# A change to a kernel

A Trainium2 kernel in raw Bass. Each change is traced through the code before it is run; then its result is given, and at the end why.

## The inputs

From the reference program:

~~~python
kernel_name = 'mk_flamingo_gated_d1_seqx_r4_9f9e9b'
~~~

The reference program's inputs, by name, type and shape:

~~~text
x: float32 [4, 1024, 256]
ctx_1024: float32 [4, 154, 256]
g_xattn: float32 [1]
g_ffn: float32 [1]
L0_xattn_Wq: float32 [256, 256]
L0_xattn_bq: float32 [256]
L0_xattn_Wk: float32 [256, 256]
L0_xattn_bk: float32 [256]
L0_xattn_Wv: float32 [256, 256]
L0_xattn_bv: float32 [256]
L0_xattn_Wo: float32 [256, 256]
L0_xattn_bo: float32 [256]
L0_ffn_W1: float32 [256, 1024]
L0_ffn_b1: float32 [1024]
L0_ffn_A1: float32 [3, 256, 8]
L0_ffn_B1: float32 [3, 8, 1024]
L0_ffn_R1: float32 [256, 3]
L0_ffn_W2: float32 [1024, 256]
L0_ffn_b2: float32 [256]
L0_ffn_A2: float32 [3, 1024, 8]
L0_ffn_B2: float32 [3, 8, 256]
L0_ffn_R2: float32 [1024, 3]
~~~

## The kernel

This version passes the check below. Parts that the changes do not touch are left out, as marked.

~~~python
from contextlib import ExitStack
import numpy as np
import concourse.bass as bass
from concourse import mybir
F32 = mybir.dt.float32
F32R = mybir.dt.float32r
ACT = mybir.ActivationFunctionType
ALU = mybir.AluOpType
AX = mybir.AxisListType
B, T, E, S, H = 4, 1024, 256, 154, 16
D = E // H
HID, NE, R = 1024, 3, 8
P = 128
CH = 512
UB = T // CH
TT = CH // P
FT = E // P
HT = HID // P
NG = H // 2
NQ = H // 4
SR = S - P
# ... lines 22 to 24 left out
HR = 64
KM = 6
# ... lines 27 to 31 left out
        self.sem, self.per = sem, per
    def at(self, n, k=None):
        return self.per * n + (self.per if k is None else k)
def build(nc, x, ctx_in, wq, wkv, wo, w1, w2, a1, lora, tables, turns, out):
    with ExitStack() as stack:
        def sb(name, shape, dt=F32):
            return stack.enter_context(nc.sbuf_tensor(name, shape, dt))
        def count(name, per):
            return Count(stack.enter_context(nc.semaphore(name)), per)
        x_ln = sb("x_ln", [P, TT, E])
        x1 = sb("x1", [P, 2, TT, E])
        xn = sb("xn", [P, TT, E])
# ... lines 44 to 50 left out
        qT = sb("qT", [P, NG, CH], F32R)
# ... lines 52 to 62 left out
        wkv_sb = sb("wkv_sb", [P, FT, 2 * E])
        wo_hi, wo_lo = (sb(f"wo_{n}", [P, 2, E], F32R) for n in ("hi", "lo"))
        a1_sb = sb("a1_sb", [P, FT, 32])
        w1_hi, w1_lo = (sb(f"w1_{n}", [P, FT, HID], F32R) for n in ("hi", "lo"))
# ... lines 67 to 78 stand in the diff
        ident_r = sb("ident_r", [P, P], F32R)
# ... lines 80 to 100 left out
        def cols(n):
# ... lines 102 to 116 stand in the diff
                        psF[:, 2, :], psX[:, 2, :], psX[:, 3, :], psX[:, 0, :])[m]
            return psF[:, (m + 1) % 3, :]
# ... lines 119 to 126 left out
        ctx_loaded = count("ctx_loaded", 32)
        tab_loaded = count("tab_loaded", 16)
        wkv_loaded = count("wkv_loaded", 16)
        w_loaded = {n: count(f"{n}_loaded", 16) for n in ("wq", "wo", "w1", "w2a", "w2b", "lora1", "lora2")}
        a1_loaded = count("a1_loaded", 16)
        w_hi = {n: count(f"{n}_hi", 1) for n in w_loaded}
        w_lo = {n: count(f"{n}_lo", 1) for n in w_loaded}
        const_p = count("const_p", 1)
        const_v = count("const_v", 1)
        gate_ready = count("gate_ready", 1)
        gbo_ready = count("gbo_ready", 1)
        ln1_stat, ln1_agg = count("ln1_stat", TT), count("ln1_agg", TT)
        ln1_eps, ln1_rstd, ln1_out = count("ln1_eps", 1), count("ln1_rstd", 2), count("ln1_out", TT)
# ... lines 140 to 146 left out
        q_ps, q_prod, q_rot = count("q_ps", 2), count("q_prod", 4), count("q_rot", 2)
# ... lines 148 to 153 left out
        sc_ps, sc_exp = count("sc_ps", 10), count("sc_exp", 10)
        pv_ps, pv_t = count("pv_ps", NQ), count("pv_t", NQ)
# ... lines 156 to 162 left out
        g2_c, g2_v, g2_e = count("g2_c", TT), count("g2_v", 16), count("g2_e", 2)
# ... lines 164 to 173 stand in the diff
        flat_h = heads_t[:, :, :, :].rearrange("p a b c -> p (a b c)")
# ... lines 175 to 178 left out
        ident_0 = q7[:, 128:256]
        ctx_0 = probs_r[:, 3, :].rearrange("p (a e) -> p a e", a=2)
# ... lines 181 to 185 left out
        def low_args(n):
            hi, lo = halves[n]
            if n in ("lora1", "lora2"):
                return dict(out=lo, in0=staged[n][64:LR, :], in1=hi[64:LR, :].bitcast(F32), op=ALU.subtract)
# ... lines 190 to 208 stand in the diff
            stage("lora2", lora[:, HID:HID + E])
            def rows_of_queries(c):
                for s in range(2):
                    sp.wait_ge(q_hi.sem, q_hi.at(c, s + 1))
                    sp.dma_start(q_dst(0, s), probs[:, 4 + s, :]).then_inc(q_rows.sem, 16)
                sp.dma_start(qT[KM::HR, :, :].bitcast(F32), zero[:, :].bitcast(F32)).then_inc(q_rows.sem, 16)
# ... lines 215 to 226 stand in the diff
            stage("w2a", w2[:, 0:n_w2])
# ... lines 228 to 236 stand in the diff
            nc.gpsimd.memset(ident_0, 0.0).then_inc(const_p.sem, 1)
            pool.wait_ge(const_p.sem, 1)
            nc.gpsimd.affine_select(out=ident_0, in_=ident_0, compare_op=ALU.not_equal, fill=1.0,
                                    base=0, pattern=[[-1, P]], channel_multiplier=1).then_inc(const_p.sem, 1)
            nc.gpsimd.memset(half[:, :], -0.5).then_inc(const_p.sem, 1)
            nc.gpsimd.memset(eps[:, :], EPS)
            nc.gpsimd.memset(zs[:, :, :].bitcast(F32), 0.0).then_inc(const_p.sem, 1)
# ... lines 244 to 249 stand in the diff
                nc.gpsimd.tensor_scalar(ln_n[:, which, :], ln_m[:, which, :, 0], -1.0, None,
                                        ALU.mult).then_inc(eps_s.sem, 1)
                pool.wait_ge(eps_s.sem, eps_s.at(c))
                nc.gpsimd.tensor_tensor(ln_r[:, which, :], ln_v[:, which, :], half[:, :],
                                        ALU.pow).then_inc(out_s.sem, 1)
                pool.wait_ge(out_s.sem, out_s.at(c, 1))
                nc.gpsimd.tensor_tensor(ln_b[:, which, :], ln_n[:, which, :], ln_r[:, which, :],
                                        ALU.mult).then_inc(out_s.sem, 1)
# ... lines 258 to 262 left out
            def stage_low(n):
                pool.wait_ge(w_hi[n].sem, 1)
                nc.gpsimd.tensor_tensor(**low_args(n)).then_inc(w_lo[n].sem, 1)
            def step(b, u, first=False, last=False):
# ... lines 267 to 279 stand in the diff
            rstd(0, ln1_agg, ln1_eps, ln1_rstd, 0)
            nc.gpsimd.memset(zero[:, :].bitcast(F32), 0.0)
            nc.gpsimd.memset(qT[:, :, :].bitcast(F32), 0.0).then_inc(q_zero.sem, 1)
# ... lines 283 to 293 left out
        def _(act):
            def copy(out_ap, in_ap, **kw):
                return nc.scalar.activation(out_ap, in_ap, ACT.Copy, **kw)
            def stage_high(n):
                act.wait_ge(w_loaded[n].sem, 16)
                copy(halves[n][0], staged[n]).then_inc(w_hi[n].sem, 1)
            def heads_high(c, f2):
                act.wait_ge(o_back.sem, o_back.at(c, f2 + 1))
                copy(oT_hi[:, f2, :], o_t[:, f2, 1, :]).then_inc(o_hi.sem, 1)
            def store(b, u, e):
                act.wait_ge(y_out.sem, y_out.at(e))
# ... lines 305 to 312 stand in the diff
                    act.wait_ge(stored.sem, stored.at(c - 2))
                else:
                    n = "wo" if u else "lora1"
                    act.wait_ge(w_lo[n].sem, 1)
                act.dma_start(x1[:, u], x_d[b, u]).then_inc(x1_loaded[u].sem, 16)
            def load_ctx(b, c):
                act.wait_ge(ln1_out.sem, ln1_out.at(c + 1))
                act.dma_start(ctx_sb[:, 0, :], ctx_in[b, 0:P]).then_inc(ctx_loaded.sem, 16)
# ... lines 321 to 324 left out
            def x2T_high(d, bank=2):
                for f in range(FT):
                    act.wait_ge(x2T_ps.sem, x2T_ps.at(d, f + 1))
                    copy(xT_hi[:, f, :], psX[:, bank + f, :]).then_inc(x2T_hi_s.sem, 1)
            def ctx_copy(b):
                act.wait_ge(ctxT_ps.sem, ctxT_ps.at(b))
                copy(ctxT[:, :, :], psF[:, CTX_BANK[b > 0], 0:2 * S].rearrange("p (f s) -> p f s", f=FT)).then_inc(ctxT_s.sem, 1)
            def normalise(which, src, c, rstd, done, free, tiles=range(TT)):
                act.wait_ge(rstd.sem, rstd.at(c))
                if free is not None:
                    act.wait_ge(free[0].sem, free[0].at(free[1]))
# ... lines 336 to 354 stand in the diff
                for s in range(2):
                    act.wait_ge(q_rot.sem, q_rot.at(c, s + 1))
                    copy(qh[:, s, :], q_c[:, s, :]).then_inc(q_hi.sem, 1)
# ... lines 358 to 378 left out
            def gate1_copy(d):
                act.wait_ge(z1T_ps.sem, z1T_ps.at(d))
                copy(zT[:, :], psO[0:LR, :]).then_inc(z1T_s.sem, 1)
            def step(b, u, first=False, second=False, last=False):
# ... lines 383 to 385 left out
                if full and not last:
                    load(b + u, 1 - u, c + 1)
# ... lines 388 to 399 stand in the diff
                    gate2_copy(e, 0)
# ... lines 401 to 407 left out
                if not first:
                    gate1_exp(d)
                    gate1_copy(d)
                    for m in range(HT):
# ... lines 412 to 415 left out
                                store(b - 1, u, e)
# ... lines 417 to 425 stand in the diff
                    load_ctx(b + 1, c)
                if first:
                    for n in ("w2b", "lora2"):
                        act.wait_ge(w_lo[n].sem, 1)
                for i, (kind, n) in enumerate(SCORE_STEPS):
                    act.wait_ge(sc_ps.sem, sc_ps.at(c, i + 1))
                    if kind == "rest":
                        dst = probs_r[:, n:n + 2, :]
                    else:
                        dst = probs[:, n % 8:n % 8 + 2, :]
                        if n >= 8:
                            act.wait_ge(pv_ps.sem, pv_ps.at(c, n // 4 - 1))
                    nc.scalar.activation(dst, psX[:, 2 * (i % 2):2 * (i % 2) + 2, :], ACT.Exp).then_inc(sc_exp.sem, 1)
                    if i == 2 and not last:
# ... lines 440 to 454 stand in the diff
            step(0, 1, second=True)
# ... lines 456 to 480 left out
        def _(dve):
# ... lines 482 to 490 left out
            def ln1_stats(c):
                dve.wait_ge(x_loaded.sem, x_loaded.at(c))
                tile_stats(0, x_ln, ln1_stat, range(TT))
                aggregate(0, c, ln1_stat, ln1_agg)
# ... lines 495 to 537 left out
            def xT_split(c):
                dve.wait_ge(xT_ps.sem, xT_ps.at(c))
                V.tensor_copy(xT_hi[:, 1, :], psF[:, 2, :]).then_inc(xT_hi_v.sem, 1)
                for f, hi_s in enumerate((xT_hi_a, xT_hi_v)):
                    dve.wait_ge(hi_s.sem, hi_s.at(c))
                    V.tensor_tensor(xT_lo[:, f, :], psF[:, 1 + f, :], xT_hi[:, f, :].bitcast(F32),
                                    ALU.subtract).then_inc(xT_lo_s.sem, 1)
            def x2T_low(d, bank=2):
                for f in range(FT):
                    dve.wait_ge(x2T_hi_s.sem, x2T_hi_s.at(d, f + 1))
                    V.tensor_tensor(xT_lo[:, f, :], psX[:, bank + f, :], xT_hi[:, f, :].bitcast(F32),
                                    ALU.subtract).then_inc(x2T_lo_s.sem, 1)
            def q_products(c, u):
                dve.wait_ge(turn_loaded.sem, turn_loaded.at(u))
# ... lines 552 to 558 stand in the diff
                for s, op in enumerate((ALU.subtract, ALU.add)):
                    V.tensor_tensor(q_c[:, s, :], q_c[:, s, :], q_s[:, s, :], op).then_inc(q_rot.sem, 1)
            def q_low(c, parts=range(2)):
                for s in parts:
                    dve.wait_ge(q_hi.sem, q_hi.at(c, s + 1))
                    V.tensor_tensor(ql[:, s, :], q_c[:, s, :], qh[:, s, :].bitcast(F32), ALU.subtract).then_inc(q_lo.sem, 1)
            def values_bias(b):
                dve.wait_ge(v_ps.sem, v_ps.at(b))
                V.tensor_tensor(v_sb[:, :, 0:D], psF[:, 2, 0:E].rearrange("p (h d) -> p h d", d=D),
                                bv_b.rearrange("p (h d) -> p h d", d=D), ALU.add).then_inc(v_evac.sem, 1)
                for j in range(4):
                    q = slice(32 * j, 32 * j + SR)
                    V.tensor_tensor(vr_sb[q, :, 32 * j:32 * j + D],
# ... lines 572 to 608 stand in the diff
                                       in1=h_hi[:, m, :].bitcast(F32), op0=ALU.max,
                                       op1=ALU.subtract).then_inc(w1_lo_s.sem, 1)
# ... lines 611 to 645 left out
            def head_low(c, f2):
                dve.wait_ge(o_hi.sem, o_hi.at(c, f2 + 1))
                V.tensor_tensor(oT_lo[:, f2, :], o_t[:, f2, 1, :], oT_hi[:, f2, :].bitcast(F32),
                                ALU.subtract).then_inc(o_lo.sem, 1)
# ... lines 650 to 661 left out
            def step(b, u, first=False, second=False, last=False):
                c = 2 * b + u
                d, e = c - 1, c - 2
# ... lines 665 to 675 stand in the diff
                    head_blocks(d, 2)
                    head_blocks(d, 3)
# ... lines 678 to 696 stand in the diff
                    gates2(e, 0)
# ... lines 698 to 703 stand in the diff
                if full:
# ... lines 705 to 717 left out
                    gates2(e, 1)
# ... lines 719 to 726 stand in the diff
                        finish(e, u, 2)
# ... lines 728 to 739 left out
                V.tensor_scalar(max_f[:, 1, :], psO[0:H // 2, :], -1.0, None, ALU.mult).then_inc(maxT_s[1].sem, 1)
                if not last:
                    xT_split(c + 1)
                if first:
                    dve.wait_ge(w_lo["w2a"].sem, 1)
                head_blocks(c, 0)
# ... lines 746 to 773 stand in the diff
            step(0, 1, second=True)
# ... lines 775 to 814 left out
        def _(pe):
            mm = nc.tensor.matmul
            ident = ident_r[:, :].bitcast(F32)
            def tokens(k):
                return slice(P * k, P * k + P)
# ... lines 820 to 825 left out
            def transpose_x2(d, bank=2):
                for n, k in enumerate((0, 2, 1, 3)):
                    done = ln2_out_v if k >= 2 else ln2_out_a
# ... lines 829 to 833 left out
            def ctx_transposed(b, src):
                pe.wait_ge(ctx_loaded.sem, ctx_loaded.at(b))
                if src is ctx_sb:
                    pe.wait_ge(xT_lo_s.sem, xT_lo_s.at(2 * b))
                bank = CTX_BANK[b > 0]
                for f in range(FT):
                    nc.tensor.transpose(psF[:, bank, S * f:S * f + P], src[:, 0, P * f:P * f + P], ident)
                    ins = nc.tensor.transpose(psF[:, bank, S * f + P:S * f + S], src[0:SR, 1, P * f:P * f + P],
                                              ident[0:SR, 0:SR])
                ins.then_inc(ctxT_ps.sem, 1)
            def project_q(c, first):
                pe.wait_ge(xT_hi_a.sem, xT_hi_a.at(c))
                pe.wait_ge(xT_hi_v.sem, xT_hi_v.at(c))
                pe.wait_ge(xT_lo_s.sem, xT_lo_s.at(c))
                if first:
                    pe.wait_ge(w_lo["wq"].sem, 1)
                for s in range(2):
# ... lines 851 to 861 stand in the diff
                pe.wait_ge(o_hi.sem, o_hi.at(d))
                pe.wait_ge(o_lo.sem, o_lo.at(d))
                for k in range(TT):
# ... lines 865 to 870 left out
                    if k % 2:
# ... lines 872 to 883 stand in the diff
                    for j in range(4):
                        ins = mm(psF[32 * j:32 * j + SR, 2, E:2 * E], ctxT[:, f, P:S], wkv_sb[:, f, E:2 * E],
                                 start=f == 0, stop=f == FT - 1)
                ins.then_inc(v_ps.sem, 1)
# ... lines 888 to 909 left out
            def hidden_main(d, m, second=False, parts=(0, 1)):
# ... lines 911 to 923 left out
                for n in range(3 * parts[0], 3 * parts[-1] + 3):
                    a, w, f = ops[n]
                    mm(hidden_bank(d, m), w[:, f, P * m:P * m + P], a[:, f, :], start=n == 0, stop=False)
            def hidden_lora(d, m):
# ... lines 928 to 947 stand in the diff
# ... lines 948 to 952 left out
            def out_tile(d, k, m0=0, m1=HT):
# ... lines 954 to 958 left out
                cs = slice(0, E if k == 3 and d is LAST else W2N)
# ... lines 960 to 995 left out
            def scores(c, i):
                if i < 2:
                    pe.wait_ge(max_red.sem, max_red.at(c, 15 + i))
                else:
# ... lines 1000 to 1011 stand in the diff
                        rows = slice(HR * hh, HR * hh + HR)
                        ins = mm(psX[:, 2 * (i % 2) + hh, :], km[rows, n // 2, hh, 0:P], qT[rows, n // 2, :],
                                 start=True, stop=True)
                ins.then_inc(sc_ps.sem, 1)
            def values_rest(c, g, first, last):
                pe.wait_ge(sc_exp.sem, sc_exp.at(c, (1, 1, 6, 6)[g]))
# ... lines 1018 to 1024 stand in the diff
                    pe.wait_ge(xT_lo_s.sem, xT_lo_s.at(c + 1, 1))
                mm(pv_bank(g), vr_sb[:, g, :], probs_r[:, g, :], start=True, stop=False)
            def values(c, part):
# ... lines 1028 to 1034 stand in the diff
            def step(b, u, first=False, second=False, last=False):
                c = 2 * b + u
                d, e = c - 1, c - 2
# ... lines 1038 to 1053 stand in the diff
                    pe.wait_ge(pv_t.sem, pv_t.at(d))
# ... lines 1055 to 1064 stand in the diff
                    out_lora(e, 0)
                    out_tile(e, 2, HT // 2, HT)
                    out_tile(e, 3, 0, HT - 2)
                if first:
                    for i in range(16):
                        max_scores(c, i)
# ... lines 1071 to 1076 stand in the diff
                    pe.wait_ge(x1_s.sem, x1_s.at(d))
# ... lines 1078 to 1104 left out
                if last:
                    pe.wait_ge(w1_hi_s.sem, w1_hi_s.at(d))
# ... lines 1107 to 1113 stand in the diff
                values_rest(c, 0, first, last)
# ... lines 1115 to 1131 left out
                values_rest(c, 2, first, last)
# ... lines 1133 to 1145 stand in the diff
                step(b, 0)
# ... lines 1147 to 1150 left out
            pe.wait_ge(pv_t.sem, pv_t.at(d, 2))
# ... lines 1152 to 1186 left out
LAST = B * UB - 1
QT_ACT = [0, 1, 2, 3, 4, 6]
F_OF_K = [0, 1, 2, 0]
def position_tables():
    f = np.float32
    base = (np.arange(0, D, 2, dtype=f) + f(0.4 * D)) / f(1.4 * D)
    inv = (f(1.0) / f(10000.0) ** (np.arange(D // 2, dtype=f) / f(D // 2))).astype(f)
    def cs(pos, down):
        pos = pos.astype(f)
        scale = (base[None, :] ** (pos[:, None] / f(E))).astype(f)
        if down:
            scale = (f(1.0) / scale).astype(f)
        ang = pos[:, None] * inv[None, :]
        c, s = np.cos(ang).astype(f) * scale, np.sin(ang).astype(f) * scale
        return np.concatenate([c, c], 1), np.concatenate([-s, s], 1)
    u, k, p = np.meshgrid(np.arange(UB), np.arange(TT), np.arange(P), indexing="ij")
    pos = (CH * u + TT * p + k).reshape(-1)
# ... lines 1204 to 1214 stand in the diff
    from concourse.bass_utils import run_bass_kernel_spmd as _run
# ... lines 1216 to 1225 stand in the diff
        n = a.shape[1]
        return _np.concatenate([a.transpose(1, 0, 2).reshape(n, NL), r, _np.zeros((n, 1), r.dtype)], 1)
# ... lines 1228 to 1233 left out
    bias = _np.concatenate([i["L0_ffn_b1"], i["L0_ffn_b2"]])
    for r in (0, 32, 64):
# ... lines 1236 to 1246 stand in the diff
    nc = _bacc.Bacc("TRN2", target_bir_lowering=False, num_devices=1, dynamic_dma_scratch_size=4096)
# ... lines 1248 to 1253 left out
~~~

## The check

Each version is built for the chip and then run in the instruction-level simulator with its race detector on. The run must end, and the outputs must be finite and agree with the reference within bounds. A version can fail by a data race, a semaphore race, a deadlock, NaN or inf, wrong values, a read of memory that it has not written, or a refusal by the build. The simulator fills memory that was never written with NaN and refuses most reads of bytes that still belong to an earlier tile.

## Change 1, to the kernel above

~~~diff
--- before.py
+++ after.py
@@ -67,12 +67,13 @@
         w2_hi, w2_lo = (sb(f"w2_{n}", [P, HT, W2N], F32R) for n in ("hi", "lo"))
         lora_sb = sb("lora_sb", [LR, HID + E], F32R)
         km = sb("km", [P, NG, 2, S], F32R)
-        kr = sb("kr", [P, 2, 5 * P], F32R)
+        kr = sb("kr", [P, NG * (P + 32) + 96], F32R)
         v_sb = sb("v_sb", [P, H, 32])
         vr_sb = sb("vr_sb", [P, NQ, P])
-        ks = sb("ks", [P, 2, NG, P], F32R)
+        k_c, k_s = sb("k_c", [P, 2, S]), sb("k_s", [P, 2, S])
+        k_hi, k_lo = sb("k_hi", [P, 2, S], F32R), sb("k_lo", [P, 2, S], F32R)
         zero = sb("zero", [2 * NG, CH], F32R)
-        ctx_sb, k_rc, k_ev, k_rs = x_ln[:, 0:2, :], x_ln[:, 0:2, :], x_ln[:, 2:4, :], xn[:, 0:2, :]
+        ctx_sb = x_ln[:, 0:2, :]
         ctxT = sb("ctxT", [P, FT, S])
         tab = sb("tab", [P, tables.shape[1]])
         turn = sb("turn", [P, UB, 2, CH])
@@ -102,15 +103,18 @@
             nonlocal o
             o += n
             return tab[:, o - n:o]
-        cos_k = cols(2 * D).rearrange("p (a r) -> p a r", a=2)
-        sin_k = cols(2 * D).rearrange("p (a r) -> p a r", a=2)
-        bk_b, bv_b, bo_b = cols(E), cols(E), cols(E)
-        g_b, mask, bq_c = cols(2), cols(2), cols(2)
+        turn_k = cols(2 * S).rearrange("p (a s) -> p a s", a=2)
+        bv_b, bo_b = cols(E), cols(E)
+        g_b, bk_c, bq_c = cols(2), cols(2), cols(2)
         psX = stack.enter_context(nc.psum_tensor("psX", [P, 4, CH], F32))
         psF = stack.enter_context(nc.psum_tensor("psF", [P, 3, CH], F32))
         psO = stack.enter_context(nc.psum_tensor("psO", [P, CH], F32))
         def pv_bank(g):
             return psF[:, g // 2, :] if g % 2 else psO[:, :]
+        def key_bank(b):
+            return (psF[:, 2, 0:2 * S] if b else psO[:, 0:2 * S]).rearrange("p (a s) -> p a s", a=2)
+        def q_bank(c, s):
+            return psX[:, s + 2 if c == 1 else s, :]
         def hidden_bank(d, m):
             if d is LAST:
                 return (psX[:, 0, :], psX[:, 1, :], psF[:, 0, :], psF[:, 1, :],
@@ -164,10 +168,11 @@
         z2T_ps, z2T_s = count("z2T_ps", 2), count("z2T_s", 2)
         y_ps, y_out, stored = count("y_ps", TT), count("y_out", TT), count("stored", 16)
         ctxT_ps, ctxT_s = count("ctxT_ps", 1), count("ctxT_s", 1)
-        k_ps, k_evac = count("k_ps", 1), count("k_evac", 2)
+        k_ps, k_prod, k_rot = count("k_ps", 1), count("k_prod", 4), count("k_rot", 2)
+        k_high_s, k_low_s = count("k_high_s", 1), count("k_low_s", 1)
+        k_rows, kr_rows = count("k_rows", 192), count("kr_rows", 192)
+        km_init, kr_zero, kr_init, v_zero = (count(n, 1) for n in ("km_init", "kr_zero", "kr_init", "v_zero"))
         v_ps, v_evac = count("v_ps", 1), count("v_evac", 5)
-        k_rot, k_split = count("k_rot", 4), count("k_split", 2)
-        km_ps, km_v, km_a = count("km_ps", 3), count("km_v", 4), count("km_a", 5)
         x_d = x.rearrange("b (u p k) e -> b u p k e", u=UB, k=TT)
         out_d = out.rearrange("b (u p k) e -> b u p k e", u=UB, k=TT)
         q6, q7 = probs[:, 6, :], probs[:, 7, :]
@@ -190,19 +195,28 @@
             return dict(out=lo, in0=staged[n], in1=hi.bitcast(F32), op=ALU.subtract)
         def q_dst(t, s):
             return qT[2 * t + s::8, :, :].bitcast(F32)
+        def key_parts():
+            return [(t, s, hh) for t in range(3) for s in range(2) for hh in range(2)]
+        def key_src(t, s, hh):
+            return (k_lo if t == 2 else k_hi)[HR * hh:HR * hh + HR, s, :].bitcast(F32)
+        def km_dst(t, s, hh):
+            return km[HR * hh + 2 * t + s:HR * hh + HR:8, :, hh, :].bitcast(F32)
+        def rest_blocks(rows, hh):
+            o = 96 * hh
+            return kr[rows, o:o + NG * (P + 32)].rearrange("p (g z) -> p g z", z=P + 32)[:, :, 0:SR]
+        def kr_dst(t, s, hh):
+            return rest_blocks(slice(HR * hh + 2 * t + s, HR * hh + HR, 8), hh).bitcast(F32)
         block = stack.enter_context(nc.Block())
         @block.sync
         def _(sp):
             sp.dma_start(x_ln[:, :, :], x_d[0, 0]).then_inc(x_loaded.sem, 16)
             def stage(n, src):
                 sp.dma_start(staged[n], src).then_inc(w_loaded[n].sem, 16)
+            sp.dma_start(wkv_sb[:, :, :], wkv.rearrange("(f p) n -> p f n", p=P)).then_inc(wkv_loaded.sem, 16)
+            sp.dma_start(tab[:, :], tables).then_inc(tab_loaded.sem, 16)
             stage("wq", wq)
             sp.dma_start(turn[:, 0], turns[0]).then_inc(turn_loaded.sem, 16)
-            sp.dma_start(tab[:, :], tables).then_inc(tab_loaded.sem, 16)
-            sp.dma_start(ctx_0[:, 0, :], ctx_in[0, 0:P]).then_inc(ctx_loaded.sem, 16)
-            sp.dma_start(ctx_0[0:SR, 1, :], ctx_in[0, P:S]).then_inc(ctx_loaded.sem, 16)
             stage("w1", w1)
-            sp.dma_start(wkv_sb[:, :, :], wkv.rearrange("(f p) n -> p f n", p=P)).then_inc(wkv_loaded.sem, 16)
             stage("wo", wo)
             sp.dma_start(a1_sb[:, :, :], a1.rearrange("p (f z) -> p f z", f=FT)).then_inc(a1_loaded.sem, 16)
             stage("lora1", lora[:, 0:HID])
@@ -215,12 +229,27 @@
                 for s in range(2):
                     sp.wait_ge(q_lo.sem, q_lo.at(c, s + 1))
                     sp.dma_start(q_dst(1, s), probs[:, s, :]).then_inc(q_rows.sem, 16)
+            def rows_of_keys(b):
+                if b:
+                    sp.wait_ge(sc_ps.sem, sc_ps.at(2 * b - 1))
+                else:
+                    sp.wait_ge(km_init.sem, 2)
+                for t, s, hh in key_parts():
+                    done = k_low_s if t == 2 else k_high_s
+                    sp.wait_ge(done.sem, done.at(b))
+                    sp.dma_start(km_dst(t, s, hh), key_src(t, s, hh)).then_inc(k_rows.sem, 16)
+            def rows_of_rest_keys(b):
+                if b == 0:
+                    sp.wait_ge(kr_init.sem, 2)
+                for t, s, hh in key_parts():
+                    sp.dma_start(kr_dst(t, s, hh), key_src(t, s, hh)[:, P:S]).then_inc(kr_rows.sem, 16)
             def rows_of_maxima(c):
                 for f in range(2):
                     sp.wait_ge(maxT_s[f].sem, maxT_s[f].at(c))
                     for hh in range(2):
                         sp.dma_start(qT[HR * hh + KM:HR * hh + KM + 1, 4 * f:4 * f + 4, :].bitcast(F32),
                                      max_f[4 * hh:4 * hh + 4, f, :].bitcast(F32)).then_inc(max_rows[f].sem, 16)
+            rows_of_keys(0)
             sp.wait_ge(q_zero.sem, 1)
             rows_of_queries(0)
             sp.wait_ge(w_lo["w1"].sem, 1)
@@ -228,9 +257,14 @@
             sp.wait_ge(w_lo["wq"].sem, 1)
             stage("w2b", w2[:, n_w2:n_w2 + W2N])
             sp.dma_start(turn[:, 1], turns[1]).then_inc(turn_loaded.sem, 16)
+            rows_of_rest_keys(0)
             rows_of_maxima(0)
             for c in range(1, B * UB):
+                if c % 2 == 0:
+                    rows_of_keys(c // 2)
                 rows_of_queries(c)
+                if c % 2 == 0:
+                    rows_of_rest_keys(c // 2)
                 rows_of_maxima(c)
         @block.gpsimd
         def _(pool):
@@ -244,6 +278,9 @@
             pool.wait_ge(const_p.sem, 4)
             nc.gpsimd.memset(zs[:, :, NL:NL + 1].bitcast(F32), 1.0)
             nc.gpsimd.memset(zs[:, :, 64 + NL:65 + NL].bitcast(F32), 1.0).then_inc(const_p.sem, 1)
+            nc.gpsimd.memset(kr[:, :].bitcast(F32), 0.0).then_inc(kr_zero.sem, 1)
+            nc.gpsimd.memset(v_sb[:, :, :], 0.0)
+            nc.gpsimd.memset(vr_sb[:, :, :], 0.0).then_inc(v_zero.sem, 1)
             def rstd(which, agg, eps_s, out_s, c):
                 pool.wait_ge(agg.sem, agg.at(c))
                 nc.gpsimd.tensor_tensor(ln_v[:, which, :], ln_m[:, which, :, 1], eps[:, :], ALU.add)
@@ -267,13 +304,12 @@
                 c = 2 * b + u
                 if not first:
                     rstd(1, ln2_agg, ln2_eps, ln2_rstd, c - 1)
+                if not last:
+                    rstd(0, ln1_agg, ln1_eps, ln1_rstd, c + 1)
                 if first:
                     for n in ("wo", "lora1", "lora2"):
                         stage_low(n)
                         pool.wait_ge(w_lo[n].sem, 1)
-                if not last:
-                    rstd(0, ln1_agg, ln1_eps, ln1_rstd, c + 1)
-                if first:
                     stage_low("w2a")
                     stage_low("w2b")
                 residual_base(b, u)
@@ -305,8 +341,8 @@
                 act.dma_start(out_d[b, u], x1[:, u]).then_inc(stored.sem, 16)
             def load(b, u, c):
                 act.wait_ge(ln1_out.sem, ln1_out.at(c - 1))
-                if u:
-                    act.wait_ge(k_split.sem, k_split.at(b))
+                if u and b:
+                    act.wait_ge(ctxT_ps.sem, ctxT_ps.at(b))
                 act.dma_start(x_ln[:, :, :], x_d[b, u]).then_inc(x_loaded.sem, 16)
             def reload(b, u, c, full):
                 if full:
@@ -336,19 +372,18 @@
                 for k in tiles:
                     nc.scalar.activation(xn[:, k, :], src[:, k, :], ACT.Identity, bias=ln_b[:, which, k:k + 1],
                                          scale=ln_r[:, which, k:k + 1]).then_inc(done.sem, 1)
-            def key_operands(b):
-                act.wait_ge(km_ps.sem, km_ps.at(b, 2))
+            def key_constants():
+                act.wait_ge(const_p.sem, 2)
+                one = [ident_0[:, HR * hh + KM:HR * hh + KM + 1].unsqueeze(2) for hh in range(2)]
                 for hh in range(2):
-                    copy(km[:, 4:8, hh, 0:P], psX[:, 3, :].rearrange("p (g s) -> p g s", g=4),
-                         scale=mask[:, hh:hh + 1]).then_inc(km_a.sem, 1)
-                act.wait_ge(km_ps.sem, km_ps.at(b, 3))
-                rest = psO[:, 0:NG * 32].rearrange("p (g s) -> p g s", g=NG)[:, :, 0:SR]
-                diagonal = kr[:, :, :].rearrange("p r (c z) -> p r c z", z=P + 32)
-                halves_r = rest.rearrange("p (r c) s -> p r c s", r=2)
-                copy(diagonal[0:HR, :, :, 0:SR], halves_r[0:HR]).then_inc(km_a.sem, 1)
-                copy(diagonal[HR:P, :, 0:2, HR:HR + SR], halves_r[HR:P, :, 0:2]).then_inc(km_a.sem, 1)
-                copy(kr[HR:P, :, 2 * P:2 * P + 320].rearrange("p r (c z) -> p r c z", z=P + 32)[:, :, :, 0:SR],
-                     halves_r[HR:P, :, 2:4]).then_inc(km_a.sem, 1)
+                    copy(km[:, :, hh, :], one[hh].to_broadcast([P, NG, S])).then_inc(km_init.sem, 1)
+                act.wait_ge(kr_zero.sem, 1)
+                for hh in range(2):
+                    rows = slice(HR * hh, HR * hh + HR)
+                    copy(rest_blocks(rows, hh), one[hh][rows].to_broadcast([HR, NG, SR])).then_inc(kr_init.sem, 1)
+            def key_high(b):
+                act.wait_ge(k_rot.sem, k_rot.at(b))
+                copy(k_hi[:, :, :], k_c[:, :, :]).then_inc(k_high_s.sem, 1)
             def q_high(c, first):
                 if not first:
                     act.wait_ge(pv_ps.sem, pv_ps.at(c - 1))
@@ -388,12 +423,8 @@
                 if second:
                     heads_high(d, 1)
                 q_high(c, first)
-                if first:
-                    load(0, 1, 1)
-                elif not second:
+                if not first and not second:
                     heads_high(d, 1)
-                if u == 0:
-                    key_operands(b)
                 if full:
                     gate2_exp(e, 0)
                 if full:
@@ -417,9 +448,11 @@
                         if m == 5 and not last:
                             normalise(0, x_ln, c + 1, ln1_rstd, ln1_out, (x2T_ps, d))
                 else:
-                    for n in ("wo", "lora1", "lora2", "w2a", "w2b"):
+                    for n in ("wo", "lora1", "lora2"):
                         stage_high(n)
                     normalise(0, x_ln, c + 1, ln1_rstd, ln1_out, (xT_ps, c))
+                    for n in ("w2a", "w2b"):
+                        stage_high(n)
                     maxima_copy(c)
                 reload(b, u, c, full)
                 if u == 1 and not last:
@@ -440,15 +473,22 @@
                         xT_high(c + 1)
                     if i == 4 and not last and u == 1:
                         ctx_copy(b + 1)
+                    if i == 8 and not last and u == 1:
+                        key_high(b + 1)
                 heads_high(c, 0)
                 if last:
                     heads_high(c, 1)
+            act.dma_start(ctx_0[:, 0, :], ctx_in[0, 0:P]).then_inc(ctx_loaded.sem, 16)
+            act.dma_start(ctx_0[0:SR, 1, :], ctx_in[0, P:S]).then_inc(ctx_loaded.sem, 16)
+            key_constants()
+            ctx_copy(0)
+            normalise(0, x_ln, 0, ln1_rstd, ln1_out, None)
+            load(0, 1, 1)
             stage_high("wq")
-            normalise(0, x_ln, 0, ln1_rstd, ln1_out, None)
+            key_high(0)
             xT_high(0)
             act.wait_ge(tab_loaded.sem, 16)
             nc.scalar.activation(gate[:, :], g_b, ACT.Tanh).then_inc(gate_ready.sem, 1)
-            ctx_copy(0)
             stage_high("w1")
             step(0, 0, first=True)
             load(1, 0, 2)
@@ -552,7 +592,7 @@
                 for s in range(2):
                     dve.wait_ge(q_ps.sem, q_ps.at(c, s + 1))
                     for dst, w in ((q_c, s), (q_s, 1 - s)):
-                        V.scalar_tensor_tensor(out=dst[:, w, :], in0=psX[:, s, :], scalar=bq_c[:, s:s + 1],
+                        V.scalar_tensor_tensor(out=dst[:, w, :], in0=q_bank(c, s), scalar=bq_c[:, s:s + 1],
                                                in1=turn[:, u, w ^ s, :], op0=ALU.add, op1=ALU.mult).then_inc(q_prod.sem, 1)
             def q_turn(c):
                 dve.wait_ge(q_prod.sem, q_prod.at(c))
@@ -572,37 +612,21 @@
                                     psF[q, 2, E:2 * E].rearrange("p (g j d) -> p g j d", j=4, d=D)[:, :, j, :],
                                     bv_b[q, :].rearrange("p (g j d) -> p g j d", j=4, d=D)[:, :, j, :],
                                     ALU.add).then_inc(v_evac.sem, 1)
-            def keys_bias(b):
+            def key_products(b):
+                if b == 0:
+                    dve.wait_ge(tab_loaded.sem, 16)
                 dve.wait_ge(k_ps.sem, k_ps.at(b))
-                V.tensor_tensor(k_ev[:, 0, :], psF[:, 2, 0:E], bk_b, ALU.add).then_inc(k_evac.sem, 1)
-                V.tensor_tensor(k_ev[0:SR, 1, :], psF[0:SR, 2, E:2 * E], bk_b[0:SR, :], ALU.add).then_inc(k_evac.sem, 1)
-            def rotate_keys(b):
-                dve.wait_ge(k_evac.sem, k_evac.at(b))
-                V.tensor_tensor(k_rc.rearrange("p a (h r) -> p a h r", r=D), k_ev.rearrange("p a (h r) -> p a h r", r=D),
-                                cos_k.unsqueeze(2).to_broadcast([P, 2, H, D]), ALU.mult).then_inc(k_rot.sem, 1)
-                for a in range(2):
-                    V.tensor_tensor(k_rs[:, a, :].rearrange("p (h r s) -> p h r s", s=2, r=D // 2),
-                                    k_ev[:, a, :].rearrange("p (h r s) -> p h r s", s=2, r=D // 2)[:, :, :, ::-1],
-                                    sin_k[:, a, :].rearrange("p (r s) -> p r s", s=2).unsqueeze(1)
-                                    .to_broadcast([P, H, D // 2, 2]), ALU.mult).then_inc(k_rot.sem, 1)
-                dve.wait_ge(k_rot.sem, k_rot.at(b, 3))
-                V.tensor_tensor(k_rc, k_rc, k_rs, ALU.add).then_inc(k_rot.sem, 1)
-                dve.wait_ge(k_rot.sem, k_rot.at(b, 4))
-                kf = k_rc.rearrange("p a (q s) -> p (a q) s", s=2)
-                kd = ks[:, :, :, :].rearrange("p a g (r z) -> p (a g r) z", z=8)
-                V.tensor_copy(kd[:, :, 0:4].rearrange("p q (t s) -> p q t s", t=2),
-                              kf.unsqueeze(2).to_broadcast([P, H * D, 2, 2])).then_inc(k_split.sem, 1)
-                dve.wait_ge(k_split.sem, k_split.at(b, 1))
-                V.tensor_tensor(kd[:, :, 4:6], kf, kd[:, :, 0:2].bitcast(F32), ALU.subtract).then_inc(k_split.sem, 1)
-            def key_operands(b):
-                dve.wait_ge(km_ps.sem, km_ps.at(b, 1))
-                for hh in range(2):
-                    V.tensor_scalar(km[:, 0:4, hh, 0:P], psX[:, 2, :].rearrange("p (g s) -> p g s", g=4),
-                                    mask[:, hh:hh + 1], None, ALU.mult).then_inc(km_v.sem, 1)
-                dve.wait_ge(km_a.sem, km_a.at(b))
-                rest = psO[:, 0:NG * 32].rearrange("p (g s) -> p g s", g=NG)[:, :, 0:SR]
-                for hh in range(2):
-                    V.tensor_scalar(km[:, :, hh, P:S], rest, mask[:, hh:hh + 1], None, ALU.mult).then_inc(km_v.sem, 1)
+                for s in range(2):
+                    for dst, w in ((k_c, s), (k_s, 1 - s)):
+                        V.scalar_tensor_tensor(out=dst[:, w, :], in0=key_bank(b)[:, s, :], scalar=bk_c[:, s:s + 1],
+                                               in1=turn_k[:, w ^ s, :], op0=ALU.add, op1=ALU.mult).then_inc(k_prod.sem, 1)
+            def key_turn(b):
+                dve.wait_ge(k_prod.sem, k_prod.at(b))
+                for s, op in enumerate((ALU.subtract, ALU.add)):
+                    V.tensor_tensor(k_c[:, s, :], k_c[:, s, :], k_s[:, s, :], op).then_inc(k_rot.sem, 1)
+            def key_low(b):
+                dve.wait_ge(k_high_s.sem, k_high_s.at(b))
+                V.tensor_tensor(k_lo[:, :, :], k_c[:, :, :], k_hi[:, :, :].bitcast(F32), ALU.subtract).then_inc(k_low_s.sem, 1)
             def h_low(d, m):
                 dve.wait_ge(w1_hi_s.sem, w1_hi_s.at(d, m + 1))
                 V.scalar_tensor_tensor(out=h_lo[:, m, :], in0=hidden_bank(d, m), scalar=0.0,
@@ -665,11 +689,8 @@
                 full = not first and not second
                 if first:
                     q_products(c, u)
-                if first:
                     q_turn(c)
-                    keys_bias(b)
                     q_low(c)
-                    rotate_keys(b)
                 else:
                     if not second:
                         q_turn(c)
@@ -678,19 +699,17 @@
                     head_norm(d, 1)
                     head_back(d, 1)
                     if second:
+                        head_low(d, 1)
+                        q_products(c, u)
                         q_turn(c)
-                        head_low(d, 1)
-                        q_low(c)
                     else:
                         q_low(c, (0,))
                         head_low(d, 1)
                         q_low(c, (1,))
+                if u == 0:
+                    values_bias(b)
                 if first:
-                    key_operands(b)
-                    values_bias(b)
-                elif u == 0:
-                    values_bias(b)
-                    key_operands(b)
+                    ln1_stats(c + 1)
                 if full:
                     copy_z2(e, 0)
                     copy_z2(e, 1)
@@ -698,6 +717,8 @@
                 if not first:
                     residual(d, 1 - u)
                     ln2_stats(d, 1 - u)
+                if second:
+                    q_low(c)
                 if full:
                     finish(e, u, 0)
                     finish(e, u, 1)
@@ -719,8 +740,6 @@
                 if first:
                     for i in range(16):
                         reduce_max(c, i)
-                        if i == 5:
-                            ln1_stats(c + 1)
                 else:
                     gates1_shift(d)
                     if full:
@@ -746,28 +765,27 @@
                 head_blocks(c, 1)
                 head_norm(c, 0)
                 head_back(c, 0)
+                head_low(c, 0)
                 if u == 1 and not last:
-                    keys_bias(b + 1)
-                    rotate_keys(b + 1)
-                head_low(c, 0)
-                if not last:
+                    key_products(b + 1)
+                    key_turn(b + 1)
+                    key_low(b + 1)
+                if not last and not first:
                     q_products(c + 1, 1 - u)
             dve.wait_ge(const_p.sem, 5)
             V.tensor_copy(ident_r[:, :], ident_0).then_inc(const_v.sem, 1)
             ln1_stats(0)
-            V.memset(ks[:, :, :, :].bitcast(F32), 0.0).then_inc(const_v.sem, 1)
-            V.memset(kr[:, :, :].bitcast(F32), 0.0).then_inc(const_v.sem, 1)
-            V.memset(v_sb[:, :, :], 0.0).then_inc(const_v.sem, 1)
-            V.memset(vr_sb[:, :, :], 0.0).then_inc(const_v.sem, 1)
-            dve.wait_ge(w_hi["wq"].sem, 1)
-            V.tensor_tensor(**low_args("wq")).then_inc(w_lo["wq"].sem, 1)
-            xT_split(0)
-            dve.wait_ge(const_v.sem, 5)
-            V.memset(ks[:, :, :, :].rearrange("p a g (h r) -> p (a g h) r", h=2)[:, :, KM:KM + 1].bitcast(F32), 1.0)
+            dve.wait_ge(v_zero.sem, 1)
             V.memset(v_sb[:, :, DSEL:DSEL + 1], 1.0)
             for j in range(4):
                 ins = V.memset(vr_sb[32 * j:32 * j + SR, :, 32 * j + DSEL:32 * j + DSEL + 1], 1.0)
             ins.then_inc(const_v.sem, 1)
+            key_products(0)
+            key_turn(0)
+            key_low(0)
+            dve.wait_ge(w_hi["wq"].sem, 1)
+            V.tensor_tensor(**low_args("wq")).then_inc(w_lo["wq"].sem, 1)
+            xT_split(0)
             dve.wait_ge(gate_ready.sem, 1)
             V.tensor_scalar(bo_b, bo_b, gate[:, 0:1], None, ALU.mult).then_inc(gbo_ready.sem, 1)
             step(0, 0, first=True)
@@ -851,11 +869,11 @@
                     n = 0
                     for a, w in ((xT_hi, wq_hi), (xT_lo, wq_hi), (xT_hi, wq_lo)):
                         for f in range(FT):
-                            ins = mm(psX[:, s, :], w[:, f, P * s:P * s + P], a[:, f, :], start=n == 0, stop=n == 5)
+                            ins = mm(q_bank(c, s), w[:, f, P * s:P * s + P], a[:, f, :], start=n == 0, stop=n == 5)
                             n += 1
                     ins.then_inc(q_ps.sem, 1)
             def project_out(d, c, second):
-                if c is not None:
+                if c is not None and not second:
                     pe.wait_ge(q_prod.sem, q_prod.at(c))
                 if second:
                     pe.wait_ge(w_lo["wo"].sem, 1)
@@ -872,12 +890,14 @@
                         ins.then_inc(wo_ps.sem, 1)
             def project_k(b):
                 pe.wait_ge(ctxT_s.sem, ctxT_s.at(b))
-                for o, n, rows in ((0, P, slice(0, P)), (E, SR, slice(P, S))):
+                for s in range(2):
                     for f in range(FT):
-                        ins = mm(psF[0:n, 2, o:o + E], ctxT[:, f, rows], wkv_sb[:, f, 0:E], start=f == 0, stop=f == FT - 1)
+                        ins = mm(key_bank(b)[:, s, :], wkv_sb[:, f, P * s:P * s + P], ctxT[:, f, :],
+                                 start=f == 0, stop=f == FT - 1)
                 ins.then_inc(k_ps.sem, 1)
             def project_v(b):
-                pe.wait_ge(k_evac.sem, k_evac.at(b))
+                if b:
+                    pe.wait_ge(k_prod.sem, k_prod.at(b))
                 for f in range(FT):
                     mm(psF[:, 2, 0:E], ctxT[:, f, 0:P], wkv_sb[:, f, E:2 * E], start=f == 0, stop=f == FT - 1)
                 for f in range(FT):
@@ -928,20 +948,11 @@
                 if m == 0:
                     pe.wait_ge(z1T_s.sem, z1T_s.at(d))
                 mm(hidden_bank(d, m), lora_sb[:, P * m:P * m + P], zT[:, :], start=False, stop=True).then_inc(w1_ps.sem, 1)
-            def key_transposes(b):
-                pe.wait_ge(k_split.sem, k_split.at(b))
-                for g in range(NG):
-                    ins = nc.tensor.transpose(psX[:, 2 + g // 4, tokens(g % 4)].bitcast(F32R), ks[:, 0, g, :], ident_r[:, :])
-                    if g % 4 == 3:
-                        ins.then_inc(km_ps.sem, 1)
-                for g in range(NG):
-                    ins = nc.tensor.transpose(psO[:, 32 * g:32 * g + SR].bitcast(F32R), ks[0:SR, 1, g, :],
-                                              ident_r[0:SR, 0:SR])
-                ins.then_inc(km_ps.sem, 1)
             def max_scores(c, i):
                 half, k, j = i // 8, i % 8 // 2, i % 2
                 if i == 0:
                     pe.wait_ge(q_rows.sem, q_rows.at(c))
+                    pe.wait_ge(k_rows.sem, k_rows.at(c // 2))
                 if i == 1 and c:
                     pe.wait_ge(g1_v.sem, g1_v.at(c - 1, 1))
                 if i >= 2:
@@ -1000,12 +1011,15 @@
                     pe.wait_ge(sc_exp.sem, sc_exp.at(c, i - 1))
                 if i % 5 == 0:
                     pe.wait_ge(max_rows[i // 5].sem, max_rows[i // 5].at(c))
+                if i == 0:
+                    pe.wait_ge(kr_rows.sem, kr_rows.at(c // 2))
                 kind, n = SCORE_STEPS[i]
                 if kind == "rest":
                     for k in range(4):
                         for hh in range(2):
                             rows = slice(HR * hh, HR * hh + HR)
-                            ins = mm(psX[:, 2 * (i % 2) + hh, :], kr[rows, n // 2, P * k:P * k + P], qT[rows, 2 * n + k, :],
+                            o = (P + 32) * (2 * n + k) + (-32, 32)[hh] * k
+                            ins = mm(psX[:, 2 * (i % 2) + hh, :], kr[rows, o:o + P], qT[rows, 2 * n + k, :],
                                      start=k == 0, stop=k == 3)
                 else:
                     for hh in range(2):
@@ -1018,7 +1032,7 @@
                 if g == 0:
                     pe.wait_ge(maxT_s[1].sem, maxT_s[1].at(c))
                     if first:
-                        pe.wait_ge(const_v.sem, 6)
+                        pe.wait_ge(const_v.sem, 2)
                 if g == 2:
                     pe.wait_ge(pv_t.sem, pv_t.at(c, 1))
                 if g == 3 and not last:
@@ -1028,7 +1042,7 @@
                 pe.wait_ge(sc_exp.sem, sc_exp.at(c, (3, 5, 8, 10)[part]))
                 for p in (2 * part, 2 * part + 1):
                     for hh in range(2):
-                        g, j = 2 * (p // 4) + hh, (p + 2 * hh) % 4
+                        g, j = 2 * (p // 4) + hh, (p % 4, 3 - p % 4)[hh]
                         ins = mm(pv_bank(g)[32 * j:32 * j + 32, :], v_sb[:, 4 * g + j, :], probs[:, 2 * (p % 4) + hh, :],
                                  start=False, stop=True)
                 ins.then_inc(pv_ps.sem, 1)
@@ -1038,16 +1052,8 @@
                 full = not first and not second
                 if first:
                     project_q(c, first)
-                    pe.wait_ge(wkv_loaded.sem, 16)
-                    project_k(b)
                 if u == 0:
-                    if first:
-                        key_transposes(b)
-                        project_v(b)
-                    else:
-                        project_v(b)
-                        pe.wait_ge(pv_t.sem, pv_t.at(d, 3))
-                        key_transposes(b)
+                    project_v(b)
                 if full:
                     pe.wait_ge(pv_t.sem, pv_t.at(d, 2))
                     out_tile(e, 0)
@@ -1055,10 +1061,8 @@
                     out_tile(e, 1)
                 if not first:
                     project_out(d, c, second)
-                if u == 0:
+                if u == 0 and not first:
                     pe.wait_ge(v_evac.sem, v_evac.at(b))
-                    pe.wait_ge(km_v.sem, km_v.at(b))
-                    pe.wait_ge(km_a.sem, km_a.at(b))
                 if full:
                     lora2_operand(e, 0)
                     out_tile(e, 2, 0, HT // 2)
@@ -1071,6 +1075,8 @@
                         if i == 9:
                             max_transposed(c, 0, first)
                 else:
+                    if second:
+                        pe.wait_ge(q_prod.sem, q_prod.at(c))
                     transpose_x2(d)
                     if full:
                         out_tile(e, 3, HT - 2, HT)
@@ -1107,7 +1113,9 @@
                     pe.wait_ge(w1_lo_s.sem, w1_lo_s.at(d))
                     out_tile(LAST - 1, 2, 0, 3)
                 else:
-                    if not first:
+                    if first:
+                        pe.wait_ge(v_evac.sem, v_evac.at(b))
+                    else:
                         pe.wait_ge(w1_lo_s.sem, w1_lo_s.at(d))
                     transpose_x(c + 1, psF[:, 1:3, :], ln1_out, xT_ps)
                 scores(c, 2)
@@ -1133,13 +1141,17 @@
                 values(c, 2)
                 if last:
                     out_tile(LAST - 1, 2, 5, 8)
-                if not last:
+                if not last and not first:
                     pe.wait_ge(sc_exp.sem, sc_exp.at(c, 9))
                     project_q(c + 1, False)
                 values(c, 3)
+                if first:
+                    project_q(c + 1, False)
             pe.wait_ge(const_v.sem, 1)
+            ctx_transposed(0, ctx_0)
+            pe.wait_ge(wkv_loaded.sem, 16)
+            project_k(0)
             transpose_x(0, psF[:, 1:3, :], ln1_out, xT_ps)
-            ctx_transposed(0, ctx_0)
             step(0, 0, first=True)
             step(0, 1, second=True)
             for b in range(1, B - 1):
@@ -1204,11 +1216,8 @@
     dim = (np.arange(P) // NG) % (D // 2)
     cq, sq = (t[:, D // 2:].reshape(UB, CH, D // 2)[:, :, dim].transpose(0, 2, 1) * f(D ** -0.5) for t in cs(pos, False))
     turns = np.stack([cq, sq], 2).astype(f)
-    pos = (np.arange(P)[:, None] + P * np.arange(2)[None, :]).reshape(-1)
-    ck, sk = (t.reshape(P, 2, 2, D // 2).transpose(0, 1, 3, 2).reshape(P, -1) for t in cs(pos, True))
-    head = np.arange(P) // HR
-    mask = np.stack([(head == 0), (head == 1)], 1).astype(f)
-    return np.concatenate([ck, sk], 1).astype(f), mask, turns
+    ck, sk = (t[:, D // 2:][:, dim].T for t in cs(np.arange(S), True))
+    return np.concatenate([ck, sk], 1).astype(f), turns
 def kernel(**inputs):
     import numpy as _np
     import concourse.bacc as _bacc
@@ -1216,10 +1225,10 @@
     i = {n: _np.asarray(a) for n, a in inputs.items()}
     dims = _np.arange(E).reshape(NG, 2, D // 2, 2)
     perm_q = dims.transpose(3, 1, 2, 0).reshape(-1)
-    order = [8 * (g // 2) + 2 * ((j + 2 * (g % 2)) % 4) + g % 2 for g in range(NQ) for j in range(4)]
+    order = [8 * (g // 2) + 2 * (j, 3 - j)[g % 2] + g % 2 for g in range(NQ) for j in range(4)]
     perm_v = _np.arange(E).reshape(H, D)[order].reshape(-1)
     wq = i["L0_xattn_Wq"].T[:, perm_q].reshape(FT, P, E).transpose(1, 0, 2).reshape(P, -1)
-    wkv = _np.concatenate([i["L0_xattn_Wk"].T, i["L0_xattn_Wv"].T[:, perm_v]], 1)
+    wkv = _np.concatenate([i["L0_xattn_Wk"].T[:, perm_q], i["L0_xattn_Wv"].T[:, perm_v]], 1)
     wo = i["L0_xattn_Wo"].T[perm_v].reshape(2, 2, 4, D, E).transpose(2, 1, 3, 0, 4).reshape(P, -1)
     w1 = i["L0_ffn_W1"].reshape(FT, P, HID).transpose(1, 0, 2).reshape(P, -1)
     def lora_router(a, r):
@@ -1236,11 +1245,10 @@
         lora[r:r + NL] = lo
     for r in (0, 64):
         lora[r + NL] = bias
-    pos, mask, turns = position_tables()
-    bq = i["L0_xattn_bq"][perm_q].reshape(2, P).T
-    rows = _np.concatenate([i["L0_xattn_bk"], i["L0_xattn_bv"][perm_v], i["L0_xattn_bo"],
-                            i["g_xattn"], i["g_ffn"]])
-    tables = _np.concatenate([pos, _np.broadcast_to(rows, (P, rows.size)), mask, bq], 1)
+    pos, turns = position_tables()
+    bk, bq = (i[f"L0_xattn_{n}"][perm_q].reshape(2, P).T for n in ("bk", "bq"))
+    rows = _np.concatenate([i["L0_xattn_bv"][perm_v], i["L0_xattn_bo"], i["g_xattn"], i["g_ffn"]])
+    tables = _np.concatenate([pos, _np.broadcast_to(rows, (P, rows.size)), bk, bq], 1)
     arrays = {"x": i["x"], "ctx": i["ctx_1024"], "wq": wq, "wkv": wkv, "wo": wo, "w1": w1, "w2": w2, "a1": a1,
               "lora": lora, "tables": tables, "turns": turns}
     arrays = {f"in_{n}_dram": _np.ascontiguousarray(a) for n, a in arrays.items()}
~~~

### Trace

1. The diff, hunk by hunk.
 - Allocations: `kr` becomes one row of 1376 columns. `ks` goes. `k_c`, `k_s`, `k_hi`, `k_lo` arrive. `k_rc`, `k_ev`, `k_rs` go.
 - Table columns: `turn_k`, `bk_c`, no `mask`; `key_bank` (psO or psF 2) and `q_bank` (psX 2:4 for c=1).
 - Semaphores `k_prod`, `k_rot` (now 2), `k_high_s`, `k_low_s`, `k_rows`, `kr_rows`, `km_init`, `kr_zero`, `kr_init`, `v_zero`.
 - SP: load order, `rows_of_keys`, `rows_of_rest_keys`.
 - Pool: memsets of `kr`, `v_sb`, `vr_sb`; `rstd` of the next unit moved ahead of the weight halves.
 - ACT: `load` waits on `ctxT_ps`; `key_constants`, `key_high` (in the score loop at i == 8); ctx loads moved here; staging reordered.
 - DVE: `key_products`, `key_turn`, `key_low`; `head_low(c, 0)` placed before them; q work of c=1 deferred.
 - PE: `project_k` makes transposed keys, `key_transposes` goes, rest windows and `values` use a new j order, waits move.
 - Host: permutations and tables.

2. Space. Removed: 5120 bytes of old `kr` and 8192 of `ks`. Added: 5504 of `kr` and 4928 of four key buffers. `tab` goes from 838 to 826 columns. The total shrinks, so no limit is approached.

3. Do the row DMAs match in shape? `key_src` is 64 partitions by 154, in order r*8+g from `perm_q`. `km_dst` takes partitions 64hh+2t+s step 8, which is 8 partitions by 8 groups by 154. The element order agrees. Parts t=0,1 carry `k_hi` and t=2 carries `k_lo`, as the old 0:4 and 4:6 columns did. The ones row 64hh+6 comes from column 64hh+6 of `ident_0`, and all other rows become zero.

4. Do rest windows pick up foreign blocks? For hh=0, block g is at 160g and the window starts at 160g-32k, giving offset 32k; block g+1 lies past the end, since 160 > 128. For hh=1 the block is at 160g+96 and the window starts at 160g+32k, giving offset 96-32k, so j=3-k. The largest end is 1120+96+128=1344, inside 1376. `values` and `order` both use 3-j for odd g. The layout closes.

5. Rotation values. `k_c[s]` holds (k+b)*cos and `k_s[1-s]` holds (k+b)*sin, and `key_turn` subtracts for s=0 and adds for s=1. Tables give 308 columns for `cols(2 * S)`, followed by bv, bo, two gates, bk, bq, in the order the slices are taken. Consistent.

6. Start-up order. ACT issues both ctx DMAs, and PE waits for the full 32. `key_constants` waits `const_p` 2 (both `ident_0` writes) and `kr_zero` 1. PE then runs `ctx_transposed(0)`, ACT `ctx_copy(0)`, PE `project_k(0)` into psO. DVE passes `ln1_stats(0)` before `v_zero`, so ACT's `normalise` of unit 0 gets its rstd. `key_high(0)` waits `k_rot` 2, supplied by `key_turn(0)`, which needs only `k_ps`. `key_low(0)` then needs `k_high_s`, and ACT's earlier `stage_high("wq")` needs only a load. No cycle at start-up.

7. Is psO reused before `key_products(0)` reads it? PE's `max_scores(0, 0)` waits `k_rows` 192, which follows `k_high_s` and `k_low_s`, hence the products. `project_v(0)` goes to psF 2 after `project_q(0)` waited `xT_lo_s`, so the split has read that bank. The `v_evac` wait stands before `transpose_x(c + 1, psF[:, 1:3, :]...)`. The bank expressions of `max_scores` are left out.

8. q of c=1. `project_q(1)` writes psX 2:4 after `values(0, 3)` has waited ten exps. Before `transpose_x2` PE waits `q_prod` for c=1. DVE in the second step does `head_low(d, 1)`, `q_products`, `q_turn`, and ACT's `q_high` can follow; `q_low` comes after `ln2_stats` and needs only `q_hi`. No cycle here.

9. Overwriting `km` and `kr` for b=1: SP waits `sc_ps.at(2 * b - 1)`, all ten score groups of c=1, before both row sets. Order holds.

10. Now `key_high(b + 1)` inside ACT's loop, first met at c=1, b=0, u=1. ACT at i=8 has waited `sc_ps.at(1, 9)` and issued that exp. Then `if i == 8 and not last and u == 1:` runs `key_high(1)`: `act.wait_ge(k_rot.sem, k_rot.at(b))` with b=1, per 2, so 4. `key_turn(0)` gave 2. The other two come only from DVE's `key_turn(1)`.

11. What stands before `key_turn(1)` on DVE? In step(0, 1) the order is `head_back(c, 0)`, `head_low(c, 0)`, then `key_products(b + 1)`, `key_turn(b + 1)`, `key_low(b + 1)`. `head_low(1, 0)` opens with `dve.wait_ge(o_hi.sem, o_hi.at(c, f2 + 1))`, the first increment of c=1.

12. Who gives it? `heads_high(c, f2)` on ACT: `copy(oT_hi[:, f2, :], ...).then_inc(o_hi.sem, 1)`. Unit 0 supplied its two, through `heads_high(c, 0)` in step 0 and `heads_high(d, 1)` in the second step. The third is `heads_high(c, 0)` of c=1, at loop indentation level, after the `for i, (kind, n)` loop. ACT cannot reach it while i=8 waits for `k_rot` 4.

13. Could another call break the ring? The printed loop tail runs from `if i == 2 and not last:` through i == 4 and i == 8 straight to `heads_high(c, 0)`; no heads call is inside. DVE wait and ACT wait are each ahead of the instruction the other needs. ScalarE and VectorE queues are strict FIFO in the Trainium skill's PSUM page, and the waits stand in each program in this order. The old code had `head_low` after the key work and no key wait in this loop. PE cannot help, since it raises neither semaphore.

14. Remaining: `load` with u=1, b≥1 waits `ctxT_ps.at(b)`, the last reader of `ctx_sb`; sound. Source reuse of `k_hi` is ordered behind `kr_rows` through `scores`. Neither adds a fault.

15. Weighing: the one fault found is the ACT/DVE ring in step(0, 1): ACT at `key_high(1)` waits for `key_turn(1)`, and DVE at `head_low(1, 0)` waits for `heads_high(1, 0)`. It holds on every schedule and comes before any output is complete. Nothing printed earlier shows a certain race or a refusal, so a deadlock is forecast.

Verdict before the run: it deadlocks (chance of passing: 3 in 100).

### Result

The version deadlocked.

~~~text
DeadlockException: Deadlock detected!
simulate(): machine quiescent with 61 timeline(s) still parked — deadlock:
  core 0 I-138: parked on SemWait { wait: SyncWait { sync_type: semaphore, id: 199, ant_name: Some("k_high_s"), wait_mode: sem_ge_imm, wait_value: Some(2), wait_reg: None }, receive_overhead_ns: 0 }
  core 0 I-1562: parked on SemWait { wait: SyncWait { sync_type: semaphore, id: 173, ant_name: Some("o_hi"), wait_mode: sem_ge_imm, wait_value: Some(3), wait_reg: None }, receive_overhead_ns: 7 }
  core 0 I-3442: parked on SemWait { wait: SyncWait { sync_type: semaphore, id: 167, ant_name: Some("sc_exp"), wait_mode: sem_ge_imm, wait_value: Some(20), wait_reg: None }, receive_overhead_ns: 29 }
[cut]
~~~

## Trying a fix

Steps 10 to 12 found it: I-1562, `o_hi` 3, is `head_low(1, 0)`; I-138, `k_high_s` 2, is the missing `key_high(1)`; I-3442, `sc_exp` 20, is the tenth exponential behind it. The message is cut. `head_low(c, 0)` must follow `key_low(b + 1)`.

~~~diff
--- before.py
+++ after.py
@@ -766,9 +766,9 @@
                 head_norm(c, 0)
                 head_back(c, 0)
-                head_low(c, 0)
                 if u == 1 and not last:
                     key_products(b + 1)
                     key_turn(b + 1)
                     key_low(b + 1)
+                head_low(c, 0)
                 if not last and not first:
                     q_products(c + 1, 1 - u)
~~~

`key_turn(1)` now needs only `k_ps`, so `key_high(1)` runs, `key_low(1)` follows, and the tenth exponential and `heads_high(1, 0)` release `head_low(1, 0)`. The place of `project_k(1)` is left out; likely it precedes `values(c, 2)`, since the tail printed after that holds no such call. No count or space changes. The remaining risk is a bank or buffer race from the second batch on, which the stop concealed. Chance of passing: 80 in 100.

The patched version passed the check.

The pass confirms that the ring is gone; the patched version was not run on a chip. The patch cures the fault and gives up the early `head_low(c, 0)`. "must follow `key_low(b + 1)`" is too strong: following `key_turn(b + 1)` breaks the ring. "needs only `k_ps`" skips `k_prod`, which `key_products` raises after `k_ps`. The place of `project_k(1)` was a guess at left-out lines. I-138 and I-3442 are waits for `key_high(1)` and for the tenth exponential, not those instructions themselves; ACT's own wait for `k_rot` 4 is not among the printed lines of the message.

## Why change 1 failed

The rule is that two engines must not each wait for something that stands behind the other's wait. It follows from the code, where the waits stand in program order, and from the strict FIFO of both queues in the Trainium skill's PSUM page. Before the change, the score loop on ACT had no wait for key work, so `heads_high(c, 0)` always came within reach. A chip would hang in the same way; not run.

The trace in hindsight. The forecast of a deadlock was right. Steps 10 to 12 decided it, and they hold. Step 6 says that `key_turn(0)` needs only `k_ps`, but `key_products(0)` also waits for `tab_loaded`; that load is issued behind no wait, so the finding of no cycle at start-up stands. Recounted: 8 × 160 + 96 = 1376 columns, 5504 bytes; four buffers of 1232 bytes make 4928; table columns 838 and 826; largest window end 1216 + 128 = 1344. The increment count of `o_hi` rested on a left-out declaration; the message fits it. Step 7 left the banks of `max_scores` open; the deadlock does not settle that, but the patched version passes with those lines unchanged. No second fault showed.

To carry over. When a wait is added on one engine, or a helper with a wait is moved ahead of other work on another, list for each wait the producer and what that producer's engine must pass first, and check that these lists do not close a ring.
